# A change to a kernel

A Trainium2 kernel in raw Bass. Each change is traced through the code before it is run; then its result is given, and at the end why.

## The inputs

From the reference program:

~~~python
kernel_name = 'mk_adaln_ffn_d1_seqx_r4_19da4c'
_drawn_inputs = setup_inputs
def setup_inputs(seed: int=0):
    np.random.seed(seed)
    _w = jnp.asarray
    def _rec_inputs():
        import jax
        import jax.numpy as jnp
        _rk = jax.random.key(seed)
        x = -7.109e-05 + 0.9999 * jax.random.normal(jax.random.fold_in(_rk, 1), (32, 64, 512), jnp.float32)
        _lenS = 64 - jax.random.randint(jax.random.fold_in(_rk, 7), (32,), 0, max(1, 64 // 4) + 1, jnp.int32)
        _lenS2 = 64 - jax.random.randint(jax.random.fold_in(_rk, 8), (32,), 0, max(1, 64 // 4) + 1, jnp.int32)
        itok_B_1_198 = jax.random.randint(jax.random.fold_in(_rk, 11), (32,), 1, 199, jnp.int32)
        return (x, itok_B_1_198)
    x, itok_B_1_198 = _rec_inputs()
    def _L0_cond_setup():
        import jax, jax.numpy as jnp
        import numpy as np
        B, C, T = (128, 64, 512)
        S, D = (200, 64)
        key = jax.random.key(seed)
        k1, k2, k3 = jax.random.split(key, 3)
        x = jax.random.normal(k1, (B, C, T), dtype=jnp.float32)
        conditions = jax.random.randint(k2, (B,), 0, S, dtype=jnp.int64)
        weights = jax.random.normal(k3, (S, C, D), dtype=jnp.float32) / jnp.sqrt(jnp.float32(C))
        return {'x': x, 'conditions': conditions, 'weights': weights}
    _L0_cond_all = _L0_cond_setup()
    _L0_cond_in = {k: v for k, v in _L0_cond_all.items() if k in ('weights',)}
    del _L0_cond_all
    def _L0_ffn_setup():
        import jax, jax.numpy as jnp
        import numpy as np
        HID = 512
        N_EXP = 32
        F_EXP = 192
        TOP_K = 6
        F_SH = 384
        B, S = (1, 256)
        key = jax.random.key(seed)
        ks = jax.random.split(key, 8)
        s = 0.02
        return {'hidden_states': jax.random.normal(ks[0], (B, S, HID), dtype=jnp.float32), 'gate_w': jax.random.normal(ks[1], (HID, N_EXP), dtype=jnp.float32) * s, 'wg': jax.random.normal(ks[2], (N_EXP, HID, F_EXP), dtype=jnp.float32) * s, 'wu': jax.random.normal(ks[3], (N_EXP, HID, F_EXP), dtype=jnp.float32) * s, 'wd': jax.random.normal(ks[4], (N_EXP, F_EXP, HID), dtype=jnp.float32) * s, 'sg': jax.random.normal(ks[5], (HID, F_SH), dtype=jnp.float32) * s, 'su': jax.random.normal(ks[6], (HID, F_SH), dtype=jnp.float32) * s, 'sd': jax.random.normal(ks[7], (F_SH, HID), dtype=jnp.float32) * s}
    _L0_ffn_all = _L0_ffn_setup()
    _L0_ffn_in = {k: v for k, v in _L0_ffn_all.items() if k in ('gate_w', 'wg', 'wu', 'wd', 'sg', 'su', 'sd')}
    del _L0_ffn_all
    return {'x': x, 'itok_B_1_198': itok_B_1_198, 'L0_cond_weights': _L0_cond_in['weights'], 'L0_ffn_gate_w': _L0_ffn_in['gate_w'], 'L0_ffn_wg': _L0_ffn_in['wg'], 'L0_ffn_wu': _L0_ffn_in['wu'], 'L0_ffn_wd': _L0_ffn_in['wd'], 'L0_ffn_sg': _L0_ffn_in['sg'], 'L0_ffn_su': _L0_ffn_in['su'], 'L0_ffn_sd': _L0_ffn_in['sd']}
def setup_inputs(seed=0):
    import zlib
    import numpy as np
    out = dict(_drawn_inputs(seed))
    spreads = {}
    factors = {'L0_ffn_gate_w': 5.004, 'L0_ffn_wg': 4.595, 'L0_ffn_wu': 4.495, 'L0_ffn_wd': 4.503}
    for name, (base, spread) in spreads.items():
        noise = np.random.default_rng([zlib.crc32(name.encode()), seed]).standard_normal(out[name].shape)
        drawn = base * np.exp(spread * noise) if base else spread * noise
        out[name] = jnp.asarray(drawn.astype(out[name].dtype))
    for name, factor in factors.items():
        out[name] = (out[name] * factor).astype(out[name].dtype)
    return out
~~~

## The kernel

This version passes the check below. Parts that the changes do not touch are left out, as marked.

~~~python
import concourse.bass as bass
from concourse import mybir
from contextlib import ExitStack
def adaln_moe_kernel(
    nc: bass.Bass,
    x: bass.AP,
    conditions: bass.AP,
    cond_weights: bass.AP,
    gate_w: bass.AP,
    wg: bass.AP,
    wu: bass.AP,
    wd: bass.AP,
# ... lines 13 to 16 left out
):
# ... lines 18 to 25 left out
    ds = bass.ds
    P = 128
    B, C, H = x.shape
    S = cond_weights.shape[0]
    E, _, F = wg.shape
    FS = sg.shape[1]
    T = B * C
    NT = T // P
    HC = H // P
    FC = 2
    FP = F // FC
    SC = FS // P
    TOPK = 6
    TILES = T * TOPK // P + E
    ROW = H + E
    GT = 4
    NG = NT // GT
    STEPS = NG * SC
    RING = 4
    SPLIT_AHEAD = 2
    WGU, WD = HC * 2 * F, FC * H
# ... lines 47 to 53 stand in the diff
    EQUAL_ABOVE = 16.635532
    rows_d = nc.dram_tensor("rows", [T + P, ROW], fp32).ap()
    sums_d = [nc.dram_tensor(f"sum{n}", [T + P, H], fp32).ap() for n in range(2)]
    x_v = x.rearrange("(i b) c t -> (b c) i t", b=2)
    out_v = out.rearrange("(i b) c t -> (b c) i t", b=2)
    sums_v = [s[0:T, :].rearrange("(i p) t -> p i t", p=P) for s in sums_d]
    ctx = ExitStack()
    with ctx:
        def sb(name, shape, dt=fp32):
            return ctx.enter_context(nc.sbuf_tensor(name, shape, dt))
        def sem(name):
            return ctx.enter_context(nc.semaphore(name))
        SGU, SD, HID = HC * 2 * FS, SC * H, SC * GT * P
        arena = sb("arena", [P, 2 * (HC * T + SGU + SD + HID)], fp32r)
        def region(at, n):
            return arena[:, at:at + n]
        at = 0
        yT = [region(at + n * HC * T, HC * T).rearrange("p (c t) -> p c t", c=HC) for n in range(2)]
        at += 2 * HC * T
        sgu_at = at
        sgu = [region(at + n * SGU, SGU).rearrange("p (c f) -> p c f", c=HC) for n in range(2)]
        at += 2 * SGU
        sd_at = at
        sdw = [region(at + n * SD, SD).rearrange("p (c h) -> p c h", c=SC) for n in range(2)]
        at += 2 * SD
        hid = [region(at + n * HID, HID).rearrange("p (c t) -> p c t", c=SC) for n in range(2)]
        ring = region(0, RING * 2 * (WGU + WD)).rearrange("p (r s n) -> p r s n", r=RING, s=2)
        at = RING * 2 * (WGU + WD)
        rowT = [region(at + n * 2 * H, 2 * H).rearrange("p (b c t) -> p b c t", b=2, c=HC) for n in range(2)]
        at += 4 * H
        assert sgu_at < at <= sd_at
        at = sd_at
        actT = [arena[0:FP, at + n * 2 * FC * P:at + (n + 1) * 2 * FC * P]
                .rearrange("p (b c t) -> p b c t", b=2, c=FC) for n in range(2)]
        raw = sb("raw", [P, 2 * (WGU + WD)])
        raw_sgu = raw[:, 0:SGU].rearrange("p (c f) -> p c f", c=HC)
        raw_sd = raw[:, SGU:SGU + SD].rearrange("p (c h) -> p c h", c=SC)
        raw_ring = raw.rearrange("p (r n) -> p r n", r=2)
        x_sb = sb("x_sb", [P, 2, GT, H])
        y_sb = sb("y_sb", [P, 4, H])
        s_sum = y_sb[:, 0:2, :]
        result = [y_sb[:, s, :] for s in range(UNROLL)]
        yT_whole = sb("yT_whole", [P, 2, HC, P])
        mix = sb("mix", [P, NT, P])
        cond_sb = sb("cond_sb", [1, B], i32)
        gate = sb("gate", [P, HC, E])
        hid_f = sb("hid_f", [P, 2, GT * P])
        zeros = sb("zeros", [P, ROW])
        row = sb("row", [P, UNROLL, ROW])
        mix_flat = mix[:, :, :].rearrange("p i d -> p (i d)")
        hots_at = TOPK * NT * E // 2
        chosen = mix_flat[:, 0:hots_at].bitcast(bf16).rearrange("p (k i e) -> p k i e", k=TOPK, i=NT)
# ... lines 106 to 115 left out
        slot_k = sb("slot_k", [P, TOPK, NT])
        slot_i = sb("slot_i", [P, TOPK, NT], i32)
        slot_part_i = sb("slot_part_i", [P, 2, TOPK, NT], i32)
        slot_part = sb("slot_part", [P, 2, TOPK, NT])
        hots = sb("hots", [P, 2, HOTS, 2, P], fp32r)
        before = sb("before", [P, P], bf16)
# ... lines 122 to 130 left out
        iota_j = sb("iota_j", [P, P])
        token_no = sb("token_no", [P, NT])
        reached = sb("reached", [E, P], bf16)
        tile_expert = sb("tile_expert", [P, 1 + TILES])
        tile_expert_i = sb("tile_expert_i", [1, TILES], i32)
        to_split = sb("to_split", [1, 2, TILES])
        to_split_i = sb("to_split_i", [1, TILES], i32)
        found = sb("found", [P, TILES])
        spare = sb("spare", [P, TILES])
        slot_token = sb("slot_token", [P, TILES], i32)
        from_idx = [sb(f"from_idx{s}", [P, 1], i32) for s in range(UNROLL)]
        to_idx = [sb(f"to_idx{s}", [P, 1], i32) for s in range(UNROLL)]
        hot = sb("hot", [P, E])
        weight = sb("weight", [P, 2])
        act_sb = sb("act_sb", [P, 2, F])
        bank = [ctx.enter_context(nc.psum_tensor(f"bank{i}", [P, 512], fp32)) for i in range(8)]
        Y_PS, YT_PS, LOGIT_PS = (bank[0], bank[1]), (bank[2], bank[3]), (bank[4], bank[5])
        RANK_PS, SMALL_PS, EXPERT_PS, SLOT_PS = bank[5], bank[6], bank[6], bank[5]
        SG_PS, SU_PS, SD_PS = (bank[0], bank[1]), (bank[2], bank[3]), (bank[4], bank[7])
# ... lines 150 to 156 stand in the diff
        experts_loaded = sem("experts_loaded")
        mix_zero = sem("mix_zero")
        pool_c = sem("pool_c")
        consts = sem("consts")
        zeros_set = sem("zeros_set")
        y_done = sem("y_done")
        y_copied = sem("y_copied")
        yT_done = sem("yT_done")
        yT_whole_set = sem("yT_whole_set")
        yT_hi_set = sem("yT_hi_set")
        yT_lo_set = sem("yT_lo_set")
        shared_hi_set = sem("shared_hi_set")
        shared_lo_set = sem("shared_lo_set")
        logits_done = sem("logits_done")
        logits_copied = sem("logits_copied")
        y_stored = [sem(f"y_stored{n}") for n in range(4)]
        dve_c = sem("dve_c")
        ranked = sem("ranked")
        scored = sem("scored")
        mask_set = sem("mask_set")
        combine_set = sem("combine_set")
        rank_done = sem("rank_done")
        count_done = sem("count_done")
        tiles_set = sem("tiles_set")
        first_done = sem("first_done")
# ... lines 182 to 188 stand in the diff
        combine_stored = sem("combine_stored")
        sg_done = sem("sg_done")
        su_done = sem("su_done")
        s_silu_set = sem("s_silu_set")
        hid_set = sem("hid_set")
        hid_hi_set = sem("hid_hi_set")
        hid_lo_set = sem("hid_lo_set")
        sd_done = sem("sd_done")
        s_sum_set = sem("s_sum_set")
        s_stored = [sem(f"s_stored{n}") for n in range(2)]
        from_idx_set = sem("from_idx_set")
        to_idx_set = sem("to_idx_set")
# ... lines 201 to 227 left out
        def over_tiles(engine, step):
            for s in range(UNROLL):
                step(0, s)
            with engine.Fori(1, LAST) as q:
                for s in range(UNROLL):
                    step(q, s)
            for s in range(UNROLL):
                step(LAST, s)
        def tile(q, s):
            q, s = q + s // UNROLL, s % UNROLL
            return q * UNROLL + s, q, s
        def first(j, n):
            return isinstance(j, int) and j < n
        def exists(j):
# ... lines 242 to 260 stand in the diff
                split = [region(sgu_at + part * SGU + n, size) for part in range(2)]
            else:
                split = [region(sd_at + part * SD + n - SGU, size) for part in range(2)]
            return raw[:, n:n + size], split[0], split[1]
        def gate_up_parts(e):
            return expert_parts(e, P, 0, WGU)
        def down_parts(e):
            return expert_parts(e, FP, WGU, WD)
        def expert_parts(e, p, n, size):
            return (raw_ring[0:p, ds(e % 2, 1), n:n + size].rearrange("p r n -> p (r n)"),
                    ring[0:p, ds(e % RING, 1), 0, n:n + size].rearrange("p r n -> p (r n)"),
                    ring[0:p, ds(e % RING, 1), 1, n:n + size].rearrange("p r n -> p (r n)"))
        @block.sync
        def _(sp):
            def load_x(g):
                sp.dma_start(x_sb[:, g % 2, :, :], x_v[:, GT * g:GT * g + GT, :]).then_inc(x_in[g % 2], 16)
# ... lines 277 to 282 stand in the diff
            sp.dma_start(raw_sd[:, :, :], sd.rearrange("(c p) h -> p c h", p=P)).then_inc(shared_in, 16)
            for i in range(NT):
                sp.wait_ge(y_copied, i + 1)
                sp.dma_start(rows_d[i * P:(i + 1) * P, 0:H], y_sb[:, i % 4, :]).then_inc(y_stored[i % 4], 16)
                if i % GT == GT - 1:
                    sp.wait_ge(y_done, i + 1)
                    load_x((i // GT + 2) % NG)
            sp.wait_ge(zeros_set, 1)
            sp.dma_start(rows_d[T:T + P, :], zeros[:, :]).then_inc(inits_stored, 16)
            sp.dma_start(sums_d[0][T:T + P, :], zeros[:, 0:H]).then_inc(inits_stored, 16)
            sp.dma_start(sums_d[1][T:T + P, :], zeros[:, 0:H]).then_inc(inits_stored, 16)
            sp.dma_start(sums_v[1], zeros[:, 0:H].rearrange("p (o h) -> p o h", o=1).to_broadcast([P, NT, H]))\
                .then_inc(inits_stored, 16)
            def load_expert(e, s):
                gu = raw_ring[:, s, 0:WGU].rearrange("p (c f) -> p c f", c=HC)
                down = raw_ring[0:FP, s, WGU:WGU + WD].rearrange("p (c h) -> p c h", c=FC)
                sp.dma_start(gu[:, :, 0:F], wg[ds(e, 1)].rearrange("e (c p) f -> p (e c) f", p=P))\
                    .then_inc(expert_in[s], 16)
                sp.dma_start(gu[:, :, F:2 * F], wu[ds(e, 1)].rearrange("e (c p) f -> p (e c) f", p=P))\
                    .then_inc(expert_in[s], 16)
                sp.dma_start(down, wd[ds(e, 1)].rearrange("e (c p) h -> p (e c) h", p=FP))\
                    .then_inc(expert_in[s], 16)
            sp.wait_ge(shared_lo_set, len(SHARED_PIECES))
            for e in range(2):
                load_expert(e, e)
            for e in range(2):
                sp.wait_ge(expert_in[e], 3 * 16)
                sp.sem_inc(experts_loaded, 1)
            for g in range(NG):
                for i in range(GT * g, GT * g + GT):
                    sp.wait_ge(s_sum_set, i + 1)
                    sp.dma_start(sums_d[0][i * P:(i + 1) * P, :], s_sum[:, i % 2, :]).then_inc(s_stored[i % 2], 16)
                if g < NG - 2:
                    load_x(g + 2)
                if g == 1:
                    sp.wait_ge(combine_set, 1)
                    sp.dma_start(rows_d[0:T, H:ROW].rearrange("(i p) e -> p i e", p=P), combine)\
                        .then_inc(combine_stored, 16)
            with sp.Fori(1, E // 2) as q:
                for s in range(2):
                    sp.wait_ge(gu_lo_set, q * 2 + s - 1)
                    sp.wait_ge(d_lo_set, q * 2 + s - 1)
                    load_expert(q * 2 + s, s)
                    sp.wait_ge(expert_in[s], (q + 1) * (3 * 16))
                    sp.sem_inc(experts_loaded, 1)
            for n in range(2):
                sp.wait_ge(added[n], 16 * (TILES // 2))
            sp.wait_ge(d_lo_set, E)
            def load_sums(g):
                if g >= 2:
                    sp.wait_ge(out_stored[g % 2], 16 * (g // 2))
                second = raw_ring[:, g % 2, 0:GT * H].rearrange("p (i h) -> p i h", h=H)
                sp.dma_start(x_sb[:, g % 2, :, :], sums_v[0][:, GT * g:GT * g + GT, :]).then_inc(sums_in[g % 2], 16)
                sp.dma_start(second, sums_v[1][:, GT * g:GT * g + GT, :]).then_inc(sums_in[g % 2], 16)
            load_sums(0)
            load_sums(1)
            for g in range(NG):
                sp.wait_ge(total_set, g + 1)
                sp.dma_start(out_v[:, GT * g:GT * g + GT, :], x_sb[:, g % 2, :, :]).then_inc(out_stored[g % 2], 16)
                if g + 2 < NG:
                    load_sums(g + 2)
            for n in range(2):
                sp.wait_ge(out_stored[n], 16 * NG // 2)
        @block.gpsimd
        def _(pool):
            nc.gpsimd.memset(mix[:, :, :], 0.0).then_inc(mix_zero, 1)
            nc.gpsimd.memset(ident[:, :], 0.0).then_inc(pool_c, 1)
            nc.gpsimd.memset(ones[:, :], 1.0).then_inc(pool_c, 1)
# ... lines 351 to 357 stand in the diff
            for to, pattern, base, down in (
                    (iota_e, [[1, E]], 0, 0), (iota_j, [[1, P]], 0, 0),
                    (token_no, [[P, NT]], 1, 1), (steps, [[P, T // P - 1]], P, 0),
# ... lines 361 to 366 stand in the diff
            pool.wait_ge(combine_stored, 16)
            pool.wait_ge(inits_stored, 16 * 4)
            def gather(q, s):
                j, q, s = tile(q, s)
                if not first(j, UNROLL):
                    pool.wait_ge(rowT_done, j - UNROLL + 1)
                    pool.wait_ge(weight_set, j - UNROLL + 1)
                    pool.sem_inc(slots_freed, 1)
                nc.gpsimd.tensor_copy(from_idx[s][:, :], slot_token[:, ds(j, 1)]).then_inc(from_idx_set, 1)
                pool.wait_ge(from_idx_set, j + 1)
                pool.sem_inc(gathers_begun, 1)
# ... lines 378 to 380 left out
            def scatter(q, s):
# ... lines 382 to 385 left out
                nc.gpsimd.tensor_copy(to_idx[s][:, :], slot_token[:, ds(j, 1)]).then_inc(to_idx_set, 1)
# ... lines 387 to 389 left out
                pool.indirect_dma_start(
                    out=sums_d[s % 2], out_offset=bass.IndirectOffsetOnAxis(ap=to_idx[s][:, 0:1], axis=0),
                    in_=result[s], in_offset=None, compute_op=ALU.add).then_inc(added[s % 2], 16)
            def step(q, s):
                j = q * UNROLL + s
                if exists(j + UNROLL):
                    gather(q, s + UNROLL)
                if not first(j, LAG):
                    scatter(q, s - LAG)
            for j in range(UNROLL):
                gather(0, j)
            for s in range(2):
                pool.wait_ge(s_stored[s], 16 * NT // 2)
            over_tiles(pool, step)
            for s in range(UNROLL - LAG, UNROLL):
# ... lines 405 to 411 stand in the diff
                    .then_inc(yT_hi_set, 1)
            for i in range(NT):
                act.wait_ge(y_done, i + 1)
                if i >= 4:
                    act.wait_ge(y_stored[i % 4], 16 * (i // 4))
                    act.wait_ge(yT_done, i - 3)
# ... lines 418 to 424 stand in the diff
            yT_high(NT - 1)
            act.wait_ge(ranked, NT)
            nc.scalar.activation(score, logit, ACT.Sigmoid).then_inc(scored, 1)
            for n in range(STEPS):
                g, f = n // SC, n % SC
                act.wait_ge(sg_done, n + 1)
                if n >= 2:
                    act.wait_ge(hid_lo_set, n - 1)
                nc.scalar.activation(hid_f[:, n % 2, :], SG_PS[n % 2][:, :], ACT.Silu).then_inc(s_silu_set, 1)
                act.wait_ge(hid_set, n + 1)
                if g >= 1:
                    act.wait_ge(sd_done, GT * g)
                nc.scalar.copy(hid[0][:, f, :], hid_f[:, n % 2, :]).then_inc(hid_hi_set, 1)
            def gate_up_high(e):
                whole, hi, _ = gate_up_parts(e)
                nc.scalar.copy(hi, whole).then_inc(gu_hi_set, 1)
            def down_high(e):
                whole, hi, _ = down_parts(e)
                nc.scalar.copy(hi, whole).then_inc(d_hi_set, 1)
            act.wait_ge(su_done, STEPS)
# ... lines 445 to 449 left out
            for s in range(2):
                act.wait_ge(s_stored[s], 16 * NT // 2)
            def rowT_high(q, s):
# ... lines 453 to 456 left out
                nc.scalar.copy(rowT[0][:, s % 2, :, :], XT_PS[s % 2].rearrange("p (c t) -> p c t", c=HC))\
# ... lines 458 to 472 left out
            def step(q, s):
# ... lines 474 to 485 left out
                e = act.value_load(to_split_i[0:1, ds(j, 1)], min_val=0, max_val=E - 1)
# ... lines 487 to 502 left out
        @block.vector
        def _(dve):
            chain = [0]
            def link(ins):
                chain[0] += 1
                ins.then_inc(dve_c, 1)
                dve.wait_ge(dve_c, chain[0])
            def subtract(lo, whole, hi):
                return nc.vector.tensor_tensor(lo, whole, hi.bitcast(fp32), ALU.subtract)
            def transposed(i):
                dve.wait_ge(yT_done, i + 1)
                if i >= 2:
# ... lines 515 to 520 stand in the diff
            def rank_experts(i):
                dve.wait_ge(logits_done, i + 1)
                nc.vector.tensor_scalar(logit[:, i, :], LOGIT_PS[i % 2][:, 0:E], EQUAL_ABOVE, None, ALU.min)\
                    .then_inc(logits_copied, 1)
                dve.wait_ge(logits_copied, i + 1)
                link(nc.vector.max(best[:, i, :], logit[:, i, :]))
                nc.vector.max_index(best_i[:, i, :], best[:, i, :], logit[:, i, :]).then_inc(ranked, 1)
# ... lines 528 to 539 stand in the diff
            dve.wait_ge(consts, 7)
            for k in range(TOPK):
                hot_k = nc.vector.tensor_tensor(
                    chosen[:, k, :, :], iota_e[:, :].rearrange("p (o e) -> p o e", o=1).to_broadcast([P, NT, E]),
                    best_f[:, :, k:k + 1].to_broadcast([P, NT, E]), ALU.is_equal)
            link(hot_k)
            at = chosen[:, 0, :, :]
            for k in range(1, TOPK):
                to = mask[:, :, :] if k == TOPK - 1 else msum[:, k % 2, :, :]
                adds = nc.vector.tensor_tensor(to, at, chosen[:, k, :, :], ALU.add)
                if k == TOPK - 1:
                    adds.then_inc(mask_set, 1)
                else:
                    link(adds)
                at = to
            def count_tiles():
                dve.wait_ge(count_done, 1)
                link(nc.vector.tensor_copy(count[:, :], SMALL_PS[0:E, 0:1]))
                link(nc.vector.tensor_scalar(steps_lt[:, :], steps[:, :], count[:, 0:1], None, ALU.is_lt))
                link(nc.vector.tensor_reduce(count[:, :], steps_lt[:, :], AX, ALU.add))
                link(nc.vector.tensor_scalar(tiles_f[:, :], count[:, :], 1.0, None, ALU.add))
                nc.vector.tensor_copy(tiles_b[:, :], tiles_f[:, 0:1].to_broadcast([E, P])).then_inc(tiles_set, 1)
            def first_tiles():
                dve.wait_ge(first_done, 1)
                link(nc.vector.tensor_copy(first_col[:, :], SMALL_PS[0:E, 1:2]))
                link(nc.vector.tensor_copy(first_row[:, :], SMALL_PS[:, 32:32 + E]))
                nc.vector.tensor_scalar(reached[:, :], iota_j[0:E, :], first_col[:, 0:1], None, ALU.is_ge)\
                    .then_inc(first_copied, 1)
                dve.wait_ge(rank_done, 1)
                link(nc.vector.scalar_tensor_tensor(
                    slot, first_row[:, :].rearrange("p (o e) -> p o e", o=1).to_broadcast([P, NT, E]), float(P),
                    RANK_PS.rearrange("p (i e) -> p i e", e=E), ALU.mult, ALU.add))
            def slots_of_choices():
                for k in range(TOPK):
                    link(nc.vector.tensor_tensor(picked[:, :, :], chosen[:, k, :, :], slot, ALU.mult))
                    link(nc.vector.tensor_reduce(slot_k[:, k, :], picked[:, :, :], AX, ALU.add))
                link(nc.vector.tensor_copy(slot_i[:, :, :], slot_k[:, :, :]))
# ... lines 577 to 583 stand in the diff
                link(nc.vector.tensor_scalar(tile_expert[:, 1:1 + TILES], EXPERT_PS[:, 64:64 + TILES], -1.0, None,
                                             ALU.add))
                link(nc.vector.tensor_copy(tile_expert_i[:, :], tile_expert[0:1, 1:1 + TILES]))
                link(nc.vector.tensor_tensor(to_split[:, 0, :], tile_expert[0:1, 1:1 + TILES],
                                             tile_expert[0:1, 0:TILES], ALU.subtract))
                link(nc.vector.scalar_tensor_tensor(to_split[:, 1, :], tile_expert[0:1, 1:1 + TILES],
                                                    float(E - SPLIT_AHEAD), to_split[:, 0, :], ALU.is_lt, ALU.mult))
                link(nc.vector.scalar_tensor_tensor(to_split[:, 0, :], tile_expert[0:1, 1:1 + TILES],
                                                    float(SPLIT_AHEAD), to_split[:, 1, :], ALU.add, ALU.mult))
                nc.vector.tensor_copy(to_split_i[:, :], to_split[:, 0, :]).then_inc(tables_set, 1)
            def weights():
                dve.wait_ge(scored, 1)
                dve.wait_ge(mask_set, 1)
                link(nc.vector.tensor_tensor(score, mask[:, :, :], score, ALU.mult))
                link(nc.vector.tensor_reduce(wsum[:, :], score, AX, ALU.add))
                link(nc.vector.tensor_scalar(wsum[:, :], wsum[:, :], 1e-20, None, ALU.add))
                link(nc.vector.reciprocal(wrec[:, :], wsum[:, :]))
                nc.vector.tensor_tensor(combine, score, wrec[:, :].rearrange("p (i o) -> p i o", o=1)
# ... lines 602 to 625 stand in the diff
                g, f = n // SC, n % SC
                dve.wait_ge(s_silu_set, n + 1)
# ... lines 628 to 644 stand in the diff
            link(nc.vector.tensor_copy(found[:, :], SLOT_PS[:, 0:TILES]))
            link(nc.vector.scalar_tensor_tensor(spare[:, :], found[:, :], 0.0, spare[:, :], ALU.is_equal, ALU.mult))
            nc.vector.scalar_tensor_tensor(slot_token[:, :], found[:, :], -1.0, spare[:, :],
                                           ALU.add, ALU.add).then_inc(slots_set, 1)
            def gate_up_low(e):
                dve.wait_ge(gu_hi_set, e + 1)
                whole, hi, lo = gate_up_parts(e)
                subtract(lo, whole, hi).then_inc(gu_lo_set, 1)
            def down_low(e):
# ... lines 654 to 662 stand in the diff
                if not first(j, 2):
                    dve.wait_ge(act_set, j - 1)
                if not first(j, 1):
                    dve.wait_ge(weight_set, j)
                nc.vector.scalar_tensor_tensor(
                    hot[:, :], iota_e[:, :], tile_expert[:, ds(j + 1, 1)], row[:, s, H:ROW],
                    ALU.is_equal, ALU.mult, accum_out=weight[:, s % 2:s % 2 + 1]).then_inc(weight_set, 1)
            def rowT_low(q, s):
                j, q, s = tile(q, s)
                dve.wait_ge(rowT_hi_set, j + 1)
                subtract(rowT[1][:, s % 2, :, :], XT_PS[s % 2].rearrange("p (c t) -> p c t", c=HC),
                         rowT[0][:, s % 2, :, :]).then_inc(rowT_lo_set, 1)
            split_at = {}
            def to_split_at(j):
                return dve.value_load(to_split_i[0:1, ds(j, 1)], min_val=0, max_val=E - 1)
            def actT_low(q, s):
                j, q, s = tile(q, s)
                dve.wait_ge(actT_hi_set, j + 1)
                subtract(actT[1][:, s % 2, :, :], AT_PS[s % 2][0:FP, 0:FC * P].rearrange("p (c t) -> p c t", c=FC),
# ... lines 682 to 711 left out
            for g in range(NG):
                dve.wait_ge(sums_in[g % 2], 32 * (g // 2 + 1))
                second = raw_ring[:, g % 2, 0:GT * H].rearrange("p (i h) -> p i h", h=H)
                nc.vector.tensor_tensor(x_sb[:, g % 2, :, :], x_sb[:, g % 2, :, :], second, ALU.add)\
                    .then_inc(total_set, 1)
        @block.tensor
        def _(pe):
            def three_passes(out_ps, operands):
                terms = [(st[a], mv[b]) for st, mv in operands for a, b in ((0, 0), (0, 1), (1, 0))]
                for n, (st, mv) in enumerate(terms):
                    last = nc.tensor.matmul(out_ps, st, mv, start=(n == 0), stop=(n == len(terms) - 1))
                return last
            def y_transposes(i):
# ... lines 725 to 727 left out
                for c in range(HC):
                    last = nc.tensor.transpose(YT_PS[i % 2][:, c * P:(c + 1) * P], y_sb[:, i % 4, c * P:(c + 1) * P],
                                               ident[:, :])
                last.then_inc(yT_done, 1)
            def logits(i):
                pe.wait_ge(yT_whole_set, i + 1)
                if i >= 2:
                    pe.wait_ge(logits_copied, i - 1)
                for c in range(HC):
                    last = nc.tensor.matmul(LOGIT_PS[i % 2][:, 0:E], yT_whole[:, i % 2, c, :], gate[:, c, :],
                                            start=(c == 0), stop=(c == HC - 1))
                last.then_inc(logits_done, 1)
# ... lines 740 to 749 stand in the diff
                nc.tensor.matmul(Y_PS[i % 2][:, :], mix[:, i, :], x_sb[:, i // GT % 2, i % GT, :],
                                 start=True, stop=True).then_inc(y_done, 1)
                if i >= 1:
                    y_transposes(i - 1)
                if i >= 2:
                    logits(i - 2)
            y_transposes(NT - 1)
# ... lines 757 to 762 stand in the diff
                                            start=(i == 0), stop=(i == NT - 1))
                last.then_inc(count_done, 1)
                nc.tensor.matmul(RANK_PS[:, :], before[:, :], mask[:, :, :].rearrange("p i e -> p (i e)"),
                                 start=True, stop=False)
                for i in range(NT - 1):
                    last = nc.tensor.matmul(RANK_PS[:, (i + 1) * E:NT * E], ones[:, :],
                                            mask[:, i:i + 1, :].to_broadcast([P, NT - 1 - i, E]),
                                            start=False, stop=(i == NT - 2))
                last.then_inc(rank_done, 1)
            def first_tiles():
                pe.wait_ge(tiles_set, 1)
                nc.tensor.matmul(SMALL_PS[0:E, 1:2], before[0:E, 0:E], tiles_b[:, 0:1], start=True, stop=True)
                nc.tensor.matmul(SMALL_PS[:, 32:32 + E], tiles_b[:, :], before[0:E, 0:E], start=True, stop=True)\
                    .then_inc(first_done, 1)
            def experts_of_tiles():
# ... lines 778 to 799 stand in the diff
                    if i >= 2:
                        pe.wait_ge(s_sum_set, i - 1)
                    t = i % GT
# ... lines 803 to 820 stand in the diff
            pe.wait_ge(slots_set, 1)
            def expert_of(j):
                return pe.value_load(tile_expert_i[0:1, ds(j, 1)], min_val=0, max_val=E - 1)
            def row_transposes(q, s):
                j, q, s = tile(q, s)
                pe.wait_ge(row_in[s], (q + 1) * 16)
                if not first(j, 2):
                    pe.wait_ge(rowT_lo_set, j - 1)
                for c in range(HC):
                    last = nc.tensor.transpose(XT_PS[s % 2][:, c * P:(c + 1) * P], row[:, s, c * P:(c + 1) * P],
                                               ident[:, :])
                last.then_inc(rowT_done, 1)
            def gate_and_up(q, s, e):
# ... lines 834 to 838 left out
                three_passes(GU_PS[s % 2][:, 0:2 * F], [
                    ([r[:, s % 2, c, :] for r in rowT],
                     [ring[:, ds(e % RING, 1), part, c * 2 * F:(c + 1) * 2 * F].rearrange("p r f -> p (r f)")
                      for part in range(2)]) for c in range(HC)]).then_inc(gu_done, 1)
            def down(q, s, e):
# ... lines 844 to 848 left out
                three_passes(D_PS[s % 2][:, :], [
                    ([a[:, s % 2, c, :] for a in actT],
                     [ring[0:FP, ds(e % RING, 1), part, WGU + c * H:WGU + (c + 1) * H].rearrange("p r h -> p (r h)")
                      for part in range(2)]) for c in range(FC)]).then_inc(down_done, 1)
            def act_transposes(q, s):
# ... lines 854 to 857 left out
                for c in range(FC):
                    last = nc.tensor.transpose(AT_PS[s % 2][0:FP, c * P:(c + 1) * P],
                                               act_sb[:, s % 2, c * FP:(c + 1) * FP], ident[:, :])
                last.then_inc(actT_done, 1)
# ... lines 862 to 897 left out
~~~

## The check

Each version is built for the chip and then run in the instruction-level simulator with its race detector on. The run must end, and the outputs must be finite and agree with the reference within bounds. A version can fail by a data race, a semaphore race, a deadlock, NaN or inf, wrong values, a read of memory that it has not written, or a refusal by the build. The simulator fills memory that was never written with NaN and refuses most reads of bytes that still belong to an earlier tile.

## Change 1, to the kernel above

~~~diff
--- before.py
+++ after.py
@@ -47,7 +47,6 @@
     UNROLL = 4
     LAST = TILES // UNROLL - 1
     LAG = 2
-    AT_ONCE = 8
     HOTS = 4
     SETS = TOPK * NT // HOTS
     HOT_STEP = STEPS - TOPK
@@ -150,7 +149,7 @@
         XT_PS, GU_PS, AT_PS, D_PS = ((bank[2 * n], bank[2 * n + 1]) for n in range(4))
         cond_in = sem("cond_in")
         x_in = [sem(f"x_in{n}") for n in range(2)]
-        mix_in = [sem(f"mix_in{n}") for n in range(2)]
+        mix_in = [sem(f"mix_in{n}") for n in range(NG)]
         gate_in = sem("gate_in")
         shared_in = sem("shared_in")
         expert_in = [sem(f"expert_in{n}") for n in range(2)]
@@ -182,7 +181,9 @@
         first_copied = sem("first_copied")
         expert_done = sem("expert_done")
         tables_set = sem("tables_set")
-        hots_set = sem("hots_set")
+        slot_part_set = sem("slot_part_set")
+        place_hots_set = sem("place_hots_set")
+        tile_hots_set = sem("tile_hots_set")
         found_done = sem("found_done")
         slots_set = sem("slots_set")
         inits_stored = sem("inits_stored")
@@ -242,19 +243,18 @@
             return not isinstance(j, int) or 0 <= j < TILES
         def adds_before(q, s):
             return q * 2 + s // 2
-        def load_mix(engine, half):
+        def load_mix(engine, groups):
             engine.wait_ge(mix_zero, 1)
             engine.wait_ge(cond_in, 16)
-            with engine.Fori(0, B // 2 // AT_ONCE) as n:
+            for g in groups:
                 _, which = nc.values_load_multi_w_load_instructions(
-                    cond_sb[0:1, ds(n * AT_ONCE + half * (B // 2), AT_ONCE)], engines=[engine.engine],
-                    min_val=0, max_val=S - 1)
+                    cond_sb[0:1, g * 2 * GT:(g + 1) * 2 * GT], engines=[engine.engine], min_val=0, max_val=S - 1)
                 for k, c in enumerate(which):
-                    i, h = n * (AT_ONCE // 2) + half * (NT // 2) + k // 2, k % 2
-                    engine.dma_start(mix[h * C:(h + 1) * C, ds(i, 1), h * C:(h + 1) * C],
-                                     cond_weights[ds(c, 1)].rearrange("s c d -> c s d")).then_inc(mix_in[half], 16)
+                    i, h = GT * g + k // 2, k % 2
+                    engine.dma_start(mix[h * C:(h + 1) * C, i, h * C:(h + 1) * C],
+                                     cond_weights[ds(c, 1)].rearrange("s c d -> (s c) d")).then_inc(mix_in[g], 16)
         SHARED_PIECES = [(n, min(512, SGU + SD - n)) for n in range(0, SGU + SD, 512)]
-        SHARED_FROM = NT - len(SHARED_PIECES)
+        SHARED_FROM = NT - 1 - len(SHARED_PIECES)
         def shared_piece(n, size):
             assert n + size <= SGU or n >= SGU
             if n < SGU:
@@ -277,6 +277,7 @@
             sp.dma_start(cond_sb[:, :], conditions.rearrange("(o b) -> o b", o=1)).then_inc(cond_in, 16)
             load_x(0)
             sp.dma_start(gate[:, :, :], gate_w.rearrange("(c p) e -> p c e", p=P)).then_inc(gate_in, 16)
+            sp.wait_ge(mix_in[0], 16 * 2 * GT)
             load_x(1)
             sp.dma_start(raw_sgu[:, :, 0:FS], sg.rearrange("(c p) f -> p c f", p=P)).then_inc(shared_in, 16)
             sp.dma_start(raw_sgu[:, :, FS:2 * FS], su.rearrange("(c p) f -> p c f", p=P)).then_inc(shared_in, 16)
@@ -351,7 +352,7 @@
             pool.wait_ge(pool_c, 2)
             nc.gpsimd.affine_select(out=ident[:, :], in_=ident[:, :], compare_op=ALU.not_equal, fill=1.0,
                                     base=0, pattern=[[-1, P]], channel_multiplier=1).then_inc(consts, 1)
-            load_mix(pool, 1)
+            load_mix(pool, range(1, NG, 2))
             nc.gpsimd.affine_select(out=before[:, :], in_=ones[:, :], compare_op=ALU.is_gt, fill=0.0,
                                     base=0, pattern=[[1, P]], channel_multiplier=-1).then_inc(consts, 1)
             nc.gpsimd.memset(zeros[:, :], 0.0).then_inc(zeros_set, 1)
@@ -361,6 +362,20 @@
                     (spare, [[0, TILES]], T + 1, 1)):
                 nc.gpsimd.iota(to[:, :], pattern=pattern, base=base, channel_multiplier=down,
                                allow_small_or_imprecise_dtypes=True).then_inc(consts, 1)
+            for n, size in SHARED_PIECES:
+                whole, hi, lo = shared_piece(n, size)
+                pool.wait_ge(shared_hi_set, n // 512 + 1)
+                nc.gpsimd.tensor_tensor(lo, whole, hi.bitcast(fp32), ALU.subtract).then_inc(shared_lo_set, 1)
+            pool.wait_ge(slot_part_set, 1)
+            for n in range(SETS):
+                k, part = n // (NT // HOTS), n % (NT // HOTS)
+                if n >= 2:
+                    pool.wait_ge(found_done, n - 1)
+                for h in range(HOTS):
+                    i = part * HOTS + h
+                    last = nc.gpsimd.tensor_scalar(hots[:, n % 2, h, 0, :], iota_j[:, :], slot_part[:, 0, k, i:i + 1],
+                                                   None, ALU.is_equal)
+                last.then_inc(place_hots_set, 1)
             pool.wait_ge(slots_set, 1)
             for n in range(4):
                 pool.wait_ge(y_stored[n], 16 * NT // 4)
@@ -405,7 +420,7 @@
                 scatter(LAST, s)
         @block.scalar
         def _(act):
-            load_mix(act, 0)
+            load_mix(act, range(0, NG, 2))
             def yT_high(i):
                 act.wait_ge(yT_whole_set, i + 1)
                 nc.scalar.copy(yT[0][:, :, i * P:(i + 1) * P], yT_whole[:, i % 2, :, :])\
@@ -418,7 +433,7 @@
                 nc.scalar.copy(y_sb[:, i % 4, :], Y_PS[i % 2][:, :]).then_inc(y_copied, 1)
                 if i >= 1:
                     yT_high(i - 1)
-                if i >= SHARED_FROM:
+                if SHARED_FROM <= i < SHARED_FROM + len(SHARED_PIECES):
                     act.wait_ge(shared_in, 48)
                     whole, hi, _ = shared_piece(*SHARED_PIECES[i - SHARED_FROM])
                     nc.scalar.copy(hi, whole).then_inc(shared_hi_set, 1)
@@ -515,6 +530,7 @@
                     dve.wait_ge(logits_done, i - 1)
                 nc.vector.tensor_copy(yT_whole[:, i % 2, :, :], YT_PS[i % 2].rearrange("p (c t) -> p c t", c=HC))\
                     .then_inc(yT_whole_set, 1)
+            def yT_low(i):
                 dve.wait_ge(yT_hi_set, i + 1)
                 subtract(yT[1][:, :, i * P:(i + 1) * P], yT_whole[:, i % 2, :, :], yT[0][:, :, i * P:(i + 1) * P])\
                     .then_inc(yT_lo_set, 1)
@@ -528,12 +544,9 @@
             for i in range(NT):
                 transposed(i)
                 if i >= 1:
+                    yT_low(i - 1)
                     rank_experts(i - 1)
-                if i >= SHARED_FROM:
-                    piece = i - SHARED_FROM
-                    dve.wait_ge(shared_hi_set, piece + 1)
-                    whole, hi, lo = shared_piece(*SHARED_PIECES[piece])
-                    subtract(lo, whole, hi).then_inc(shared_lo_set, 1)
+            yT_low(NT - 1)
             rank_experts(NT - 1)
             dve.wait_ge(ranked, NT)
             link(nc.vector.tensor_copy(best_f[:, :, :], best_i[:, :, :]))
@@ -577,7 +590,7 @@
                 nc.vector.tensor_scalar(slot_part_i[:, 0, :, :], slot_i[:, :, :], P - 1, None, ALU.bitwise_and)
                 link(nc.vector.tensor_scalar(slot_part_i[:, 1, :, :], slot_i[:, :, :], P.bit_length() - 1, None,
                                              ALU.logical_shift_right))
-                link(nc.vector.tensor_copy(slot_part[:, :, :, :], slot_part_i[:, :, :, :]))
+                nc.vector.tensor_copy(slot_part[:, :, :, :], slot_part_i[:, :, :, :]).then_inc(slot_part_set, 1)
             def tables():
                 dve.wait_ge(expert_done, 1)
                 nc.vector.memset(tile_expert[:, 0:1], -1.0)
@@ -602,24 +615,24 @@
                                         .to_broadcast([P, NT, E]), ALU.mult).then_inc(combine_set, 1)
             def one_hots(k, part):
                 n = k * (NT // HOTS) + part
+                dve.wait_ge(slot_part_set, 1)
                 if n >= 2:
                     dve.wait_ge(found_done, n - 1)
                 for h in range(HOTS):
                     i = part * HOTS + h
-                    nc.vector.tensor_scalar(hots[:, n % 2, h, 0, :], iota_j[:, :], slot_part[:, 0, k, i:i + 1],
-                                            None, ALU.is_equal)
                     last = nc.vector.tensor_scalar(hots[:, n % 2, h, 1, :], iota_j[:, :], slot_part[:, 1, k, i:i + 1],
                                                    token_no[:, i:i + 1], ALU.is_equal, ALU.mult)
-                last.then_inc(hots_set, 1)
+                last.then_inc(tile_hots_set, 1)
             between = {1: [count_tiles], 2: [first_tiles], 3: [slots_of_choices], 4: [tables, weights]}
-            def add_x(g):
-                dve.wait_ge(x_in[g % 2], 16 * (NG // 2 + g // 2 + 1))
-                for i in range(GT * g, GT * g + GT):
-                    dve.wait_ge(sd_done, i + 1)
-                    if i >= 2:
-                        dve.wait_ge(s_stored[i % 2], 16 * (i // 2))
-                    nc.vector.tensor_tensor(s_sum[:, i % 2, :], SD_PS[i % 2][:, :], x_sb[:, g % 2, i % GT, :],
-                                            ALU.add).then_inc(s_sum_set, 1)
+            def add_x(i):
+                g = i // GT
+                if i % GT == 0:
+                    dve.wait_ge(x_in[g % 2], 16 * (NG // 2 + g // 2 + 1))
+                dve.wait_ge(sd_done, i + 1)
+                if i >= 2:
+                    dve.wait_ge(s_stored[i % 2], 16 * (i // 2))
+                nc.vector.tensor_tensor(s_sum[:, i % 2, :], SD_PS[i % 2][:, :], x_sb[:, g % 2, i % GT, :],
+                                        ALU.add).then_inc(s_sum_set, 1)
             for n in range(4):
                 dve.wait_ge(y_stored[n], 16 * NT // 4)
             for n in range(STEPS):
@@ -628,17 +641,18 @@
                 dve.wait_ge(su_done, n + 1)
                 nc.vector.tensor_tensor(hid_f[:, n % 2, :], hid_f[:, n % 2, :], SU_PS[n % 2][:, :],
                                         ALU.mult).then_inc(hid_set, 1)
-                k = n - HOT_STEP
-                if k >= 0:
+                k = n + 1 - HOT_STEP
+                if 0 <= k < TOPK:
                     one_hots(k, 0)
                     one_hots(k, 1)
+                dve.wait_ge(hid_hi_set, n + 1)
+                subtract(hid[1][:, f, :], hid_f[:, n % 2, :], hid[0][:, f, :]).then_inc(hid_lo_set, 1)
                 if f == 0 and g >= 1:
-                    add_x(g - 1)
-                if k >= 0:
+                    for i in range(GT * (g - 1), GT * g):
+                        add_x(i)
+                if 0 <= k < TOPK:
                     for part in range(2, NT // HOTS):
                         one_hots(k, part)
-                dve.wait_ge(hid_hi_set, n + 1)
-                subtract(hid[1][:, f, :], hid_f[:, n % 2, :], hid[0][:, f, :]).then_inc(hid_lo_set, 1)
                 for routing in between.get(n, []):
                     routing()
             dve.wait_ge(found_done, SETS)
@@ -654,9 +668,12 @@
                 dve.wait_ge(d_hi_set, e + 1)
                 whole, hi, lo = down_parts(e)
                 subtract(lo, whole, hi).then_inc(d_lo_set, 1)
+            for i in range(NT - GT, NT - 2):
+                add_x(i)
             gate_up_low(0)
+            add_x(NT - 2)
             down_low(0)
-            add_x(NG - 1)
+            add_x(NT - 1)
             def weigh(q, s):
                 j, q, s = tile(q, s)
                 dve.wait_ge(row_in[s], (q + 1) * 16)
@@ -740,10 +757,9 @@
             pe.wait_ge(consts, 1)
             pe.wait_ge(gate_in, 16)
             for i in range(NT):
-                if i % (NT // 2) == 0:
-                    pe.wait_ge(mix_in[i // (NT // 2)], 16 * (B // 2))
                 if i % GT == 0:
                     g = i // GT
+                    pe.wait_ge(mix_in[g], 16 * 2 * GT)
                     pe.wait_ge(x_in[g % 2], 16 * (g // 2 + 1))
                 if i >= 2:
                     pe.wait_ge(y_copied, i - 1)
@@ -757,6 +773,7 @@
             logits(NT - 2)
             logits(NT - 1)
             def count_and_rank():
+                pe.wait_ge(consts, 7)
                 pe.wait_ge(mask_set, 1)
                 for i in range(NT):
                     last = nc.tensor.matmul(SMALL_PS[0:E, 0:1], mask[:, i, :], ones[:, 0:1],
@@ -778,22 +795,19 @@
                 pe.wait_ge(first_copied, 1)
                 nc.tensor.matmul(EXPERT_PS[:, 64:64 + TILES], ones[0:E, :], reached[:, :], start=True, stop=True)\
                     .then_inc(expert_done, 1)
-            def find_tokens(k):
-                for part in range(NT // HOTS):
-                    n = k * (NT // HOTS) + part
-                    pe.wait_ge(hots_set, n + 1)
-                    for h in range(HOTS):
-                        last = nc.tensor.matmul(SLOT_PS[:, 0:TILES], hots[:, n % 2, h, 0, :], hots[:, n % 2, h, 1, :],
-                                                start=(n == 0 and h == 0), stop=(n == SETS - 1 and h == HOTS - 1))
-                    last.then_inc(found_done, 1)
-            def shared_gate_up(n):
+            def find_tokens(k, part):
+                n = k * (NT // HOTS) + part
+                pe.wait_ge(place_hots_set, n + 1)
+                pe.wait_ge(tile_hots_set, n + 1)
+                for h in range(HOTS):
+                    last = nc.tensor.matmul(SLOT_PS[:, 0:TILES], hots[:, n % 2, h, 0, :], hots[:, n % 2, h, 1, :],
+                                            start=(n == 0 and h == 0), stop=(n == SETS - 1 and h == HOTS - 1))
+                last.then_inc(found_done, 1)
+            def shared_product(n, ps, at, done):
                 g, f = n // SC, n % SC
-                if n >= 2:
-                    pe.wait_ge(hid_set, n - 1)
-                for ps, at, done in ((SG_PS, 0, sg_done), (SU_PS, FS, su_done)):
-                    three_passes(ps[n % 2][:, :], [
-                        ([w[:, c, at + f * P:at + (f + 1) * P] for w in sgu],
-                         [y[:, c, g * GT * P:(g + 1) * GT * P] for y in yT]) for c in range(HC)]).then_inc(done, 1)
+                three_passes(ps[n % 2][:, :], [
+                    ([w[:, c, at + f * P:at + (f + 1) * P] for w in sgu],
+                     [y[:, c, g * GT * P:(g + 1) * GT * P] for y in yT]) for c in range(HC)]).then_inc(done, 1)
             def shared_down(g):
                 pe.wait_ge(hid_lo_set, SC * (g + 1))
                 for i in range(GT * g, GT * g + GT):
@@ -803,18 +817,26 @@
                     three_passes(SD_PS[i % 2][:, :], [
                         ([h[:, f, t * P:(t + 1) * P] for h in hid], [w[:, f, :] for w in sdw])
                         for f in range(SC)]).then_inc(sd_done, 1)
-            pe.wait_ge(yT_lo_set, NT)
             pe.wait_ge(shared_lo_set, len(SHARED_PIECES))
-            pe.wait_ge(consts, 7)
             between = {1: count_and_rank, 2: first_tiles, 3: experts_of_tiles}
             for n in range(STEPS):
-                shared_gate_up(n)
+                k = n - HOT_STEP
+                if n % SC == 0:
+                    pe.wait_ge(yT_lo_set, GT * (n // SC + 1))
+                if n >= 2:
+                    pe.wait_ge(hid_set, n - 1)
+                shared_product(n, SG_PS, 0, sg_done)
+                if k >= 0:
+                    find_tokens(k, 0)
+                    find_tokens(k, 1)
+                shared_product(n, SU_PS, FS, su_done)
+                if k >= 0:
+                    find_tokens(k, 2)
+                    find_tokens(k, 3)
                 if n % SC == 0 and n > 0:
                     shared_down(n // SC - 1)
                 if n in between:
                     between[n]()
-                if n >= HOT_STEP:
-                    find_tokens(n - HOT_STEP)
             shared_down(NG - 1)
             pe.wait_ge(s_sum_set, NT)
             pe.wait_ge(tables_set, 1)
~~~

### Trace

1. Hunks, in order.
 - `AT_ONCE` goes; `mix_in` becomes NG semaphores.
 - `hots_set` is replaced by `slot_part_set`, `place_hots_set` and `tile_hots_set`.
 - `load_mix` is unrolled by group; `SHARED_FROM` moves down by one.
 - SP waits on `mix_in[0]` before `load_x(1)`.
 - Pool loads odd groups, takes over the shared low parts (`sgu`, `sdw`) and the place half of `hots`.
 - ACT loads even groups and bounds its shared piece test.
 - DVE: `yT_low` is split off and delayed; `slots_of_choices` signals; `one_hots` writes only half 1; `add_x` is per tile; the order inside the STEPS loop changes; the tail `add_x` calls are spread out.
 - PE: per-group mix waits, `consts` wait moved, `find_tokens` per part, gate and up products separated, `yT_lo_set` waited per group.

2. Constants: T = 2048, NT = 16, HC = 4, F = 192, FS = 384, SC = 3, GT = 4, NG = 4, STEPS = 12, HOT_STEP = 6, SETS = 24, NT // HOTS = 4. SGU = 3072 and SD = 1536, so SHARED_PIECES has 9 entries and SHARED_FROM = 6. ACT handles pieces at i = 6..14, nine trips, so indices 0..8 are covered.

3. Mix loads. Group g reads `cond_sb[0:1, 8g:8g+8]`, with k = 0..7 giving i = 4g..4g+3 and both halves h. Eight DMAs of 16 give 128 = `16 * 2 * GT`, which PE awaits at i = 4g. For g = 3: columns 24..31, i = 12..15. The destination is 64 partitions by 64 columns, and the source `(s c) d` is 64 by 64. Each `mix_in[g]` is awaited only at its full total, so a partial completion cannot pass. SP's wait for `mix_in[0]` depends on ACT, which needs `mix_zero` and `cond_in`; SP has issued the latter already. No cycle is found there.

4. Shared low parts on Pool. Does Pool touch data that is not ready? It waits `shared_hi_set` at n // 512 + 1, and ACT's copy of that piece follows `shared_in` 48. The operands are all SBUF, so the ban on GpSimd with PSUM is not met. SP reloads `raw` only after `shared_lo_set` 9, and PE begins its products after the same count. Closed by those waits.

5. `yT_low` delayed. `transposed(i)` overwrites `yT_whole[:, i % 2]`; for i = 2, `yT_low(0)` ran in trip 1 and had waited `yT_hi_set` 1. In the last trip, `transposed(15)` overwrites slot 1 after `yT_low(13)`, which ran in trip 14. `yT_low(15)` follows the loop. PE waits 4, 8, 12, 16 at n = 0, 3, 6, 9, which matches the columns each group reads.

6. Hots. Do Pool and DVE write before PE reads, and is the slot free? Pool writes `hots[:, n % 2, h, 0, :]` and DVE half 1; both wait `found_done` at n - 1 from n = 2. Each `last` increment comes on the fourth op of one in-order engine. Pool's waits on `slot_part_set` come after DVE's `wait_ge(consts, 7)`, so `iota_j` is complete. `slot_part` is written before DVE's step 4 and first used at n = 5 (k = 0). At n = 10, k = 5; at n = 11, k = 6 is excluded. PE runs `find_tokens` with k = 0..5 at n = 6..11. DVE's part 2 at step 5 waits `found_done` 1, which PE can give at its step 6 after the gate product; that product needs `hid_set` 5, already given. This pairing advances by itself.

7. The new order in DVE's step. After `hid_set`, the code now runs `dve.wait_ge(hid_hi_set, n + 1)` and the `hid[1]` subtract, then `if f == 0 and g >= 1:` the `add_x(i)` calls. Previously `add_x(g - 1)` stood before the `hid_hi_set` wait. Can ACT raise `hid_hi_set` while the adds are pending? Trips n = 0, 1, 2 have g = 0: ACT has no `sd_done` wait, so `hid_hi_set` reaches 3, and DVE brings `hid_lo_set` to 3.

8. Trip n = 3 (g = 1, f = 0). PE issues both products for n = 3, needing `hid_set` 2, then `shared_down(0)`. That waits `hid_lo_set` 3, already met. Tiles i = 0 and i = 1 run, giving `sd_done` 2. At i = 2, `pe.wait_ge(s_sum_set, i - 1)` needs `s_sum_set` 1.
 - ACT at n = 3 does its Silu, waits `hid_set` 4, which DVE gives, then `if g >= 1: act.wait_ge(sd_done, GT * g)`, needing 4. Its copy that raises `hid_hi_set` to 4 is behind this wait.
 - DVE at n = 3 has k = -2, so no one-hots, and stops at `hid_hi_set` 4. `add_x(0)`, the first thing that raises `s_sum_set`, is after that wait.

9. Is there another source for any of the three? `s_sum_set` is incremented only in `add_x`, and the tail calls for i = 12..15 are after the whole loop. `sd_done` comes only from `shared_down`, one per tile; its two PSUM banks allow two tiles before the wait, and ACT needs four. `hid_hi_set` comes only from the ACT copy. DVE, ACT and PE wait on each other: DVE for `hid_hi_set` 4, ACT for `sd_done` 4, PE for `s_sum_set` 1. The Trainium skill's page "Debugging Trainium Hangs" names an unsatisfiable set of semaphore waits as a usual cause of a hang. No timing avoids this one.

10. Remaining places. The tail order `add_x(12)`, `add_x(13)`, `gate_up_low(0)`, `add_x(14)` would matter only after the loop, which is not reached. Routing at n = 1 and n = 2 precedes the stop: PE's `consts` 7 is now awaited in `count_and_rank`, ahead of its first reads of `ones` and `before`, and the Pool iotas that supply it depend on nothing later.

11. Weighing. The mix loads, shared parts, delayed `yT_low` and split hots close on their waits. The cycle at n = 3 is certain on every schedule and no earlier fault appeared in the printed lines. The forecast is that the run stops there with three engines waiting.

Verdict before the run: it deadlocks (chance of passing: 2 in 100).

### Result

The version deadlocked.

~~~text
DeadlockException: Deadlock detected!
simulate(): machine quiescent with 54 timeline(s) still parked — deadlock:
  core 0 I-117: parked on SemWait { wait: SyncWait { sync_type: semaphore, id: 156, ant_name: Some("s_sum_set"), wait_mode: sem_ge_imm, wait_value: Some(1), wait_reg: None }, receive_overhead_ns: 0 }
  core 0 I-1243: parked on SemWait { wait: SyncWait { sync_type: semaphore, id: 155, ant_name: Some("sd_done"), wait_mode: sem_ge_imm, wait_value: Some(4), wait_reg: None }, receive_overhead_ns: 8 }
  core 0 I-2481: parked on SemWait { wait: SyncWait { sync_type: semaphore, id: 153, ant_name: Some("hid_hi_set"), wait_mode: sem_ge_imm, wait_value: Some(4), wait_reg: None }, receive_overhead_ns: 7 }
  core 0 I-4242: parked on SemWait { wait: SyncWait { sync_type: semaphore, id: 156, ant_name: Some("s_sum_set"), wait_mode: sem_ge_imm, wait_value: Some(1), wait_reg: None }, receive_overhead_ns: 29 }
[cut]
~~~

## Trying a fix

Steps 8 and 9 hold: the parked waits are DVE's `hid_hi_set` 4, ACT's `sd_done` 4, and `s_sum_set` 1 twice, for PE and SP. The rest is cut. The repair must run `add_x` before `dve.wait_ge(hid_hi_set, n + 1)`, leaving one-hot parts 2 and 3 after both.

~~~diff
--- before.py
+++ after.py
@@ -646,9 +646,9 @@
                     one_hots(k, 0)
                     one_hots(k, 1)
-                dve.wait_ge(hid_hi_set, n + 1)
-                subtract(hid[1][:, f, :], hid_f[:, n % 2, :], hid[0][:, f, :]).then_inc(hid_lo_set, 1)
                 if f == 0 and g >= 1:
                     for i in range(GT * (g - 1), GT * g):
                         add_x(i)
+                dve.wait_ge(hid_hi_set, n + 1)
+                subtract(hid[1][:, f, :], hid_f[:, n % 2, :], hid[0][:, f, :]).then_inc(hid_lo_set, 1)
                 if 0 <= k < TOPK:
                     for part in range(2, NT // HOTS):
~~~

At n = 3, 6 and 9 PE's `shared_down` needs only `hid_lo_set` n, already given, so the adds free its banks, `sd_done` reaches `GT * g`, and ACT copies. One-hot part 2 then waits `found_done` 4k + 1, which PE gives at its next step. No count changes. The remaining risk is what the stop hid: Pool's place hots with one increment per four writes, and the tail order beside left-out ACT lines. A pass is likely. Chance of passing: 86 in 100.

The patched version passed the check.

The run confirms that the deadlock is gone and nothing behind it fails; it was not run on a chip. The patch cures the fault with the waits unchanged, giving up only the place of the subtract ahead of the adds in trips 3, 6 and 9. "needs only `hid_lo_set` n" holds for the first two tiles at n = 3; every other tile also waits for `s_sum_set`, and at n = 6 and 9 the first two of the group find that count already given by the earlier adds. "must run `add_x` before" is stricter than the code asks: the last tile of the group waits for `s_sum_set` i - 1, so only the first two adds of each group have to stand before the `hid_hi_set` wait. Parts 2 and 3 likewise have to follow only those two adds, not the subtract.

## Why change 1 failed

An engine's stream stops at an unmet wait, so a wait may not stand ahead of work that its own increment needs. This follows from the code. Before the change, `add_x(g - 1)` stood ahead of the `hid_hi_set` wait. ACT's `sd_done` wait keeps `hid[0]` from being overwritten while `shared_down` reads it, so it has to stay. A chip would hang as well.

The trace in hindsight. The forecast of the trace was right. Step 8 decided it, with step 9 ruling out another source for the three semaphores; both hold. The patched version keeps the mix loads, Pool's shared parts, the delayed `yT_low` and the split `hots`, and passes with them, which agrees with what steps 3 to 6 conclude. In step 6, "first used at n = 5" is true of DVE only: Pool is not tied to the steps and may read `slot_part` as soon as `slot_part_set` is raised, which is safe because the increment is on the copy that writes it. The cycle rested on no left-out line.

To carry over. When a wait is moved ahead of other work in one engine's stream, follow its increment back through the other engines, beginning with the first trip where their guarded waits switch on, here g = 1, and check that none needs the work now placed behind it.
